# A change to a kernel

A Trainium2 kernel in raw Bass for eight cores. Each change is traced through the code before it is run; then its result is given, and at the end why.

## The inputs

From the reference program:

~~~python
kernel_name = 'mk_seq_preln_d1_jaxref_1024_a084f7'
def setup_inputs(seed: int = 0):
    np.random.seed(seed)
    _w = jnp.asarray
    def _L0_attn_setup():
        import jax, jax.numpy as jnp
        import numpy as np
        D_MODEL = 1024
        NUM_HEADS = 16
        OMEGA_0 = 30.0
        D_K = D_MODEL // NUM_HEADS
        def _siren_uniform(key, shape, fan_in, omega_0=OMEGA_0):
            bound = np.sqrt(6.0 / fan_in) / omega_0
            return jax.random.uniform(key, shape, minval=-bound, maxval=bound, dtype=jnp.float32)
        key = jax.random.key(seed)
        ks = jax.random.split(key, 9)
        B, S = (2, 2048)
        x = jax.random.normal(ks[0], (B, S, D_MODEL), dtype=jnp.float32)
        Wq = _siren_uniform(ks[1], (D_MODEL, D_MODEL), D_MODEL)
        bq = _siren_uniform(ks[2], (D_MODEL,), D_MODEL)
        Wk = _siren_uniform(ks[3], (D_MODEL, D_MODEL), D_MODEL)
        bk = _siren_uniform(ks[4], (D_MODEL,), D_MODEL)
        Wv = _siren_uniform(ks[5], (D_MODEL, D_MODEL), D_MODEL)
        bv = _siren_uniform(ks[6], (D_MODEL,), D_MODEL)
        Wo = _siren_uniform(ks[7], (D_MODEL, D_MODEL), D_MODEL)
        bo = _siren_uniform(ks[8], (D_MODEL,), D_MODEL)
        return {'x': x, 'Wq': Wq, 'bq': bq, 'Wk': Wk, 'bk': bk, 'Wv': Wv, 'bv': bv, 'Wo': Wo, 'bo': bo}
    _L0_attn_in = _L0_attn_setup()
    def _L0_ffn_setup():
        import jax, jax.numpy as jnp
        import numpy as np
        def _bitlinear(x, w_latent):
            scale = jax.lax.stop_gradient(jnp.clip(jnp.mean(jnp.abs(w_latent), axis=1, keepdims=True), 1e-05, None))
            tern = jnp.clip(jnp.round(w_latent / scale), -1.0, 1.0)
            w = w_latent + jax.lax.stop_gradient(tern - w_latent)
            return x @ (w * scale).T
        key = jax.random.key(seed)
        ks = jax.random.split(key, 6)
        dim, hidden, rank = (1024, 4096, 16)
        B, S = (4, 4096)
        x = jax.random.normal(ks[0], (B, S, dim), dtype=jnp.float32)
        w_fc = 0.02 * jax.random.normal(ks[1], (hidden, dim), dtype=jnp.float32)
        w_proj = 0.02 * jax.random.normal(ks[2], (dim, hidden), dtype=jnp.float32)
        u = 0.02 * jax.random.normal(ks[3], (hidden, rank), dtype=jnp.float32)
        v = 0.02 * jax.random.normal(ks[4], (rank, dim), dtype=jnp.float32)
        fast_b = jax.random.normal(ks[5], (rank, rank), dtype=jnp.float32)
        gate = jnp.float32(0.05)
        return {'x': x, 'fast_b': fast_b, 'w_fc': w_fc, 'w_proj': w_proj, 'u': u, 'v': v, 'gate': gate}
    _L0_ffn_in = _L0_ffn_setup()
    _d = {
        "L0_attn_x": _L0_attn_in["x"],
        "L0_attn_Wq": _L0_attn_in["Wq"],
        "L0_attn_bq": _L0_attn_in["bq"],
        "L0_attn_Wk": _L0_attn_in["Wk"],
        "L0_attn_bk": _L0_attn_in["bk"],
        "L0_attn_Wv": _L0_attn_in["Wv"],
        "L0_attn_bv": _L0_attn_in["bv"],
        "L0_attn_Wo": _L0_attn_in["Wo"],
        "L0_attn_bo": _L0_attn_in["bo"],
        "L0_ffn_fast_b": _L0_ffn_in["fast_b"],
        "L0_ffn_w_fc": _L0_ffn_in["w_fc"],
        "L0_ffn_w_proj": _L0_ffn_in["w_proj"],
        "L0_ffn_u": _L0_ffn_in["u"],
        "L0_ffn_v": _L0_ffn_in["v"],
        "L0_ffn_gate": _L0_ffn_in["gate"],
    }
    _x0 = _d["L0_attn_x"]
    _d["L0_attn_x"] = jax.random.normal(jax.random.fold_in(jax.random.key(seed), 1), (4, 4096, 1024), dtype=_x0.dtype)
    del _x0
    return _d
~~~

## The kernel

This version passes the check below. Parts that the changes do not touch are left out, as marked.

~~~python
import numpy as np
import concourse.bass as bass
import concourse.mybir as mybir
from concourse.bass_utils import run_bass_kernel_spmd
F32 = mybir.dt.float32
F16 = mybir.dt.float16
BF16 = mybir.dt.bfloat16
AF = mybir.ActivationFunctionType
ALU = mybir.AluOpType
AX = mybir.AxisListType
D, T, FF = 1024, 2048, 4096
ZS = 30.0 / 8.0
EPS = 1e-5
LAM = 65.0 * 65.0 / 64.0
CA = 64.0 / 65.0
LCA = 65.0
KF = 65.0 / 64.0
RND = 12582912.0
NG = 160
# ... lines 20 to 49 stand in the diff
def pj_wo(tt):
# ... lines 51 to 62 stand in the diff
    def din(name, shape):
        return nc.dram_tensor(name, shape, F32, kind="ExternalInput").ap()
    def dscr(name, shape, dt):
        return nc.dram_tensor(name, shape, dt, kind="Internal").ap()
    x_h = (din("x_own", [T, D]), din("x_oth", [T, D]))
    xT_h = (din("xT_own", [D, T]), din("xT_oth", [D, T]))
    wT_h = (din("wqT", [D, D]), din("wkT", [D, D]), din("wvT", [D, D]), din("woT", [D, D]))
    bq_h, bk_h = din("bq", [128, 8]), din("bk", [128, 8])
    bv_h, bo_h = din("bv", [128, D]), din("bo", [128, D])
    wfc_h, wfcT_h = din("wfc", [FF, D]), din("wfcT", [D, FF])
    wpj_h, wpjT_h = din("wproj", [D, FF]), din("wprojT", [FF, D])
    uT_h, v_h = din("uT4", [128, FF]), din("v", [16, D])
    fbT_h, gate_h = din("fbT", [16, 16]), din("gate", [128, 1])
    out_h = nc.dram_tensor("out", [T, D], F32, kind="ExternalOutput").ap()
# ... lines 77 to 81 left out
    tfc_d = dscr("tfc_d", [D, FF], BF16)
    u_d = dscr("u_d", [128, FF], BF16)
    x1_d = dscr("x1_d", [T, D], F32)
    x2_d = [dscr(f"x2_d{b}", [128, 8192], BF16) for b in range(2)]
    B0 = 16512
    def at(name, off, shape, dt):
        return nc.alloc_sbuf_tensor_at(name, shape, dt, offset=B0 + off).ap()
    def ring(name, off, n, cols, dt, size):
        return [at(f"{name}{i}", off + i * cols * size, [128, cols], dt) for i in range(n)]
# ... lines 91 to 97 stand in the diff
    TV = ring("TV", 178176, 2, 512, F32, 4)
    VHL = ring("VHL", 182272, 2, 2048, BF16, 2)
    TC = ring("TC", 190464, 2, 512, F32, 4)
    TO = ring("TO", 194560, 2, 512, BF16, 2)
# ... lines 102 to 108 stand in the diff
    BV = at("BV", 204800, [128, 1024], F32)
    KS = [at(f"KS{c}", 32768 + 8192 * c, [128, 2048], F16) for c in range(6)]
    VS = [at(f"VS{c}", 36864 + 8192 * c, [128, 2048], BF16) for c in range(6)]
    SIN = ring("SIN", 81920, 3, 3072, F32, 4)
    LO = ring("LO", 118784, 2, 3072, BF16, 2)
# ... lines 114 to 120 stand in the diff
    L2 = ring("L2_", 73728, 2, 1024, BF16, 2)
    BO = at("BO", 77824, [128, 1024], F32)
    X2T = ring("X2T", 110592, 2, 8192, BF16, 2)
    PW1 = ring("PW1_", 81920, 2, 512, F32, 4)
    PR1 = at("PR1", 86016, [128, 1024], F32)
    TFC = ring("TFC", 32768, 2, 4096, BF16, 2)
    PW2 = ring("PW2_", 0, 2, 512, F32, 4)
    PR2 = at("PR2", 4096, [128, 1024], F32)
    X1 = ring("X1_", 0, 2, 1024, F32, 4)
    SPJ = at("SPJ", 8192, [128, 1024], F32)
    RT = ring("RT", 12288, 3, 512, F32, 4)
    XVS = at("XVS", 18432, [128, 512], BF16)
    U = at("U", 20480, [128, FF], BF16)
    TPJ = (ring("TPJa", 28672, 2, 1024, BF16, 2) + ring("TPJb", 49152, 30, 1024, BF16, 2))
    R2 = at("R2", 143360, [128, 32768], BF16)
    pos = [208896]
    def small(name, cols, dt=F32, size=4):
        ap = at(name, pos[0], [128, cols], dt)
# ... lines 139 to 152 left out
    mv2 = at("mv2", pos[0], [128, 32], F32)
    sd2, rr2, nm2 = ring("st2_", pos[0] + 128, 3, 16, F32, 4)
# ... lines 155 to 165 left out
    def w_f32(i, dc, eh):
        c = dc * 1024 + eh * 512
        return W[i % 3][:, c:c + 512]
# ... lines 169 to 189 left out
        return R2[:, c:c + 512]
    def sin_hi(g, a, b):
        return SIN[g % 3].bitcast(BF16).rearrange("p (n two) -> p n two", two=2)[:, a:b, 1]
    def k_st(pc, kt, hh, half):
        c = hh * 1024 + kt % 8 * 128 + half * 64
        return KS[(4 * pc + kt // 8) % 6][:, c:c + 64]
    def v_st(pc, kt, hl, hh):
        c = kt % 8 * 256 + hl * 128 + hh * 64
# ... lines 198 to 209 stand in the diff
    s_w = [sem(f"s_w{i}") for i in range(2)]
    s_kv = [sem(f"s_kv{i}") for i in range(6)]
    s_q = [sem(f"s_q{i}") for i in range(2)]
    s_bo, s_u, s_spj = sem("s_bo"), sem("s_u"), sem("s_spj")
    s_xb = [sem(f"s_xb{i}") for i in range(3)]
    s_tfc = [sem(f"s_tfc{i}") for i in range(2)]
    s_x2ld = [sem(f"s_x2ld{i}") for i in range(2)]
    s_x1 = [sem(f"s_x1_{i}") for i in range(2)]
# ... lines 218 to 224 left out
    s_mm, s_qkt, s_qkh, s_hl = sem("s_mm"), sem("s_qkt"), sem("s_qkh"), sem("s_hl")
    s_vt, s_vhi, s_vlo = sem("s_vt"), sem("s_vhi"), sem("s_vlo")
    s_xtfree, s_mv, s_sd, s_st = sem("s_xtfree"), sem("s_mv"), sem("s_sd"), sem("s_st")
    s_xc, s_xn, s_xh, s_x2 = sem("s_xc"), sem("s_xn"), sem("s_xh"), sem("s_x2")
    s_wab, s_mx, s_mxp, s_wsc = sem("s_wab"), sem("s_mx"), sem("s_mxp"), sem("s_wsc")
# ... lines 230 to 232 left out
    s_absp, s_rp, s_tpk = sem("s_absp"), sem("s_rp"), sem("s_tpk")
    s_fvp, s_fv = sem("s_fvp"), sem("s_fv")
# ... lines 235 to 238 left out
    s_xn2, s_hi2, s_lo2 = sem("s_xn2"), sem("s_hi2"), sem("s_lo2")
    s_trh, s_trl, s_trhe, s_trle = sem("s_trh"), sem("s_trl"), sem("s_trhe"), sem("s_trle")
    s_xvp, s_xvh, s_xvs = sem("s_xvp"), sem("s_xvh"), sem("s_xvs")
    s_fc, s_rt, s_fcf = sem("s_fc"), sem("s_rt"), sem("s_fcf")
    s_r2hi, s_r2lo = sem("s_r2hi"), sem("s_r2lo")
    s_pj, s_pjf = sem("s_pj"), sem("s_pjf")
    with nc.Block() as block:
        @block.sync
# ... lines 247 to 257 stand in the diff
                    sp.wait_ge(s_x2, 4 * (q - 2))
# ... lines 259 to 278 stand in the diff
                else:
                    sp.wait_ge(s_tk, j - 1)
                k, i = j // 9, j % 9
                src = (wfcT_h[i * 128:(i + 1) * 128, k * 512:(k + 1) * 512] if i < 8
                       else uT_h[:, k * 512:(k + 1) * 512])
                sp.dma_start(out=TC[j % 2], in_=src).then_inc(s_w[j % 2], 16)
            def store_task(j):
# ... lines 286 to 290 left out
            def store_qk(g):
                b, kind, j = group(g)
                n = qk_before(g)
                sp.wait_ge(s_hl, n + 1)
                dst, c = (q_d, b * 512) if kind == "q" else (k_d, b * 512)
# ... lines 296 to 303 left out
            def load_q(u):
                if u >= 2:
                    sp.wait_ge(s_z, 32 * (u - 1))
                for part in range(2):
                    src = q_d[u // 4, :, part, (u % 4) * 512:(u % 4 + 1) * 512]
                    sp.dma_start(out=QS[u % 2][part * 64:(part + 1) * 64, :]
                                 .rearrange("p (h t) -> p h t", t=512),
                                 in_=src.rearrange("(h p) t -> p h t", p=64)).then_inc(s_q[u % 2], 16)
            def load_k(pc, p):
# ... lines 313 to 316 left out
                for part in range(2):
                    src = k_d[pc, :, part, p * 1024:(p + 1) * 1024]
                    sp.dma_start(out=KS[c % 6][part * 64:(part + 1) * 64, :]
                                 .rearrange("p (h t) -> p h t", t=1024),
                                 in_=src.rearrange("(h p) t -> p h t", p=64)).then_inc(s_kv[c % 6], 16)
            def load_v(pc, p):
                c = 4 * pc + p
                sp.dma_start(out=VS[c % 6], in_=v_d[pc, :, p * 8:(p + 1) * 8, :].rearrange("p k e -> p (k e)")
                             ).then_inc(s_kv[c % 6], 16)
            sp.dma_start(out=bqk[:, 0:8], in_=bq_h).then_inc(s_small, 16)
            sp.dma_start(out=bqk[:, 8:16], in_=bk_h).then_inc(s_small, 16)
            sp.dma_start(out=gate, in_=gate_h).then_inc(s_small, 16)
            sp.dma_start(out=fbT[0:16, :], in_=fbT_h).then_inc(s_small, 16)
            for t in range(4):
# ... lines 331 to 356 stand in the diff
                if 1 <= i <= NG and group(i - 1)[1] != "v":
                    store_qk(i - 1)
                if 2 <= i <= NG + 1 and group(i - 2)[1] == "v" and v_before(i - 2) % 2 == 1:
                    store_v(v_before(i - 2) // 2)
                for j in range(NT):
                    if i == task_slot(j) + 1:
                        store_task(j)
# ... lines 364 to 369 stand in the diff
                        sp.wait_ge(s_hlst[r], 512)
                    for r in range(2):
                        sp.wait_ge(s_vst[r], 16 * 14)
                    sp.wait_ge(s_x2, 64)
                    load_q(0)
                    for p in range(4):
                        load_k(0, p)
                        if p < 3:
                            load_v(0, p)
            for r in range(2):
                sp.wait_ge(s_vst[r], 256)
            load_v(0, 3)
            for r in range(2):
                sp.wait_ge(s_tst[r], 16 * 36)
# ... lines 384 to 403 stand in the diff
                        load_v(pc + 1, p)
                if qt == 0 and pc < 7:
# ... lines 406 to 412 stand in the diff
                                     allow_slow_non_contiguous=True).then_inc(s_rpst, 16)
            sp.wait_ge(s_rpst, 32)
            def load_pr(dst):
                sp.dma_start(out=dst, in_=rp_d.to_broadcast([128, 1024])).then_inc(s_pr, 16)
            def load_pj(j):
                f, e = PJ[j]
                if j >= 2:
                    sp.wait_ge(s_tpk, j - 1)
                buf = PW1 if j < 20 else PW2
                sp.dma_start(out=buf[j % 2], in_=wpjT_h[f * 128:(f + 1) * 128, e * 512:(e + 1) * 512]
                             ).then_inc(s_pw[j % 2], 16)
            def load_xb(tt):
# ... lines 425 to 427 left out
                sp.dma_start(out=XB[tt % 3], in_=x_h[0][tt * 128:(tt + 1) * 128, :]
# ... lines 429 to 499 left out
        def _(pe):
            def stats_rows(b):
                pe.wait_ge(s_st, b + 1)
                if b > 0:
                    pe.wait_ge(s_bc, b)
                for n in range(8):
                    last = pe.matmul(PS[6 + n // 4][:, (n % 4) * 128:(n % 4 + 1) * 128],
                                     lhsT=st[:, n:n + 1].to_broadcast([128, 128]), rhs=idnf,
                                     start=True, stop=True)
# ... lines 509 to 514 stand in the diff
                    pe.wait_ge(s_rb, 5)
                for n in range(2):
                    last = pe.matmul(PS[5][:, n * 128:(n + 1) * 128],
                                     lhsT=mx2[:, 2 * i + n:2 * i + n + 1].to_broadcast([128, 128]),
                                     rhs=idnf, start=True, stop=True)
                last.then_inc(s_mxp, 1)
# ... lines 521 to 527 stand in the diff
                    pe.wait_ge(s_wsc, 4)
                for n in range(4):
                    last = pe.matmul(PS[5][:, n * 128:(n + 1) * 128],
                                     lhsT=rfc[:, 4 * k + n:4 * k + n + 1].to_broadcast([128, 128]),
                                     rhs=idnf, start=True, stop=True)
                last.then_inc(s_rbp, 1)
# ... lines 534 to 550 stand in the diff
                    if g == rb_slot(k) + 2:
                        scale_rows(k)
                if g in MAXROWS:
                    max_rows(MAXROWS[g])
                if g >= 5:
                    if group(g - 5)[1] != "v":
                        pe.wait_ge(s_qkt, qk_before(g - 5) + 1)
# ... lines 558 to 564 stand in the diff
                    if b == 0 and kind == "v" and j < 2:
                        pe.wait_ge(s_wc, 32 + 8 * j + dc + 1)
                    if kind == "v":
                        tt, eh = j // 2, j % 2
                        x = slice(tt * 128, (tt + 1) * 128)
                        pe.matmul(PS[g % 5], lhsT=xp_h(b, dc)[:, x], rhs=w_h(2, dc, eh),
                                  start=(dc == 0), stop=False)
                        last = pe.matmul(PS[g % 5], lhsT=xp_2(b, dc)[:, x], rhs=w_l(2, dc, eh),
                                         start=False, stop=(dc == 7))
                    else:
                        i = 0 if kind == "q" else 1
# ... lines 576 to 580 left out
                last.then_inc(s_mm, 1)
            pe.wait_ge(s_qkt, SQK)
            pe.wait_ge(s_vt, SV)
            pe.wait_ge(s_fv, 1)
# ... lines 585 to 720 left out
                        for hl in range(2):
                            last = pe.matmul(PS[3 + n % 3], lhsT=r2(hl, f)[:, tt * 128:(tt + 1) * 128],
                                             rhs=TPJ[f][:, eh * 512:(eh + 1) * 512],
                                             start=(k == 0 and hl == 0), stop=(k == 31 and hl == 1))
                    last.then_inc(s_pj, 1)
        @block.vector
        def _(ve):
# ... lines 728 to 739 stand in the diff
                last = ve.bn_aggr(mv[:, 2 * t:2 * t + 2], bst[:, o:o + 12])
                if t == 3:
                    last.then_inc(s_mv, 1)
            def ln_rows(b):
                ve.wait_ge(s_sd, b + 1)
                if b > 0:
                    ve.wait_ge(s_bcp, b)
                ve.drain()
                ve.tensor_copy(out=st[:, 0:4], in_=mv.rearrange("p (t j) -> p t j", j=2)[:, :, 0])
                ve.reciprocal(st[:, 4:8], sd).then_inc(s_st, 1)
# ... lines 750 to 756 left out
            def ln_mul(b, dc):
                if b > 0:
                    ve.wait_ge(s_xc, 8 * (b - 1) + dc + 1)
                ve.tensor_tensor(xt(b, dc), xt(b, dc), BC[:, 512:1024], ALU.mult).then_inc(s_xn, 1)
            def ln_x2(b, dc):
                ve.wait_ge(s_xh, 8 * b + dc + 1)
                ve.scalar_tensor_tensor(xp_2(b, dc), xp_h(b, dc), -CA, xt(b, dc),
                                        ALU.mult, ALU.add).then_inc(s_x2, 1)
            def w_max3(p):
                ve.wait_ge(s_wl[3][p], 16)
                ve.tensor_reduce(mxp[:, 8 + p:9 + p], W[0][:, p * 2048:(p + 1) * 2048],
                                 AX.X, ALU.max, apply_absolute_value=True)
            def w_max_all(i):
                if i < 3:
                    ve.wait_ge(s_wab, 8 * i + 8)
                c, n = 8 * (i % 2), 8 if i < 3 else 4
                ve.drain()
                ve.tensor_reduce(mx2[:, 2 * i:2 * i + 1], mxp[:, c:c + n], AX.X, ALU.max)
                if i < 2:
                    if i == 0:
                        ve.wait_ge(s_small, 64)
                    last = ve.tensor_reduce(mx2[:, 2 * i + 1:2 * i + 2], bqk[:, 8 * i:8 * i + 8],
                                            AX.X, ALU.max, apply_absolute_value=True)
                elif i == 2:
                    ve.wait_ge(s_bv, 16)
                    last = ve.tensor_reduce(mx2[:, 5:6], BV, AX.X, ALU.max, apply_absolute_value=True)
                else:
                    last = ve.memset(mx2[:, 7:8], 0.0)
                last.then_inc(s_mx, 1)
            def w_scales(i):
# ... lines 787 to 816 left out
                last.then_inc(s_wsc, 1)
                ve.drain()
            def conv(c):
                i, eh, dc = c // 16, c % 16 // 8, c % 8
                w = TC[c % 2] if c < 48 else CT
                ve.wait_ge(s_t1, c + 1)
                ve.tensor_scalar(w_h(i, dc, eh), w, 1.0 / LAM, 0.0, ALU.mult, ALU.add)
                ve.drain()
                ve.scalar_tensor_tensor(w_l(i, dc, eh), w_h(i, dc, eh), -LCA, w,
                                        ALU.mult, ALU.add).then_inc(s_wc, 1)
            def fv_task():
# ... lines 828 to 836 left out
                ve.tensor_tensor(o3[:, :, 96:112], f3, o3[:, :, 0:16], ALU.subtract).then_inc(s_fv, 1)
# ... lines 838 to 845 left out
            def scales_pj():
                ve.wait_ge(s_absp, 32)
                ve.tensor_reduce(spj[:, 0:8], spj_p.rearrange("p (r c) -> p r c", c=4), AX.X, ALU.add)
                ve.drain()
                ve.tensor_scalar(spj[:, 0:8], spj[:, 0:8], 1e-5, 0.0, ALU.max, ALU.add)
                ve.drain()
                ve.reciprocal(spj[:, 8:16], spj[:, 0:8]).then_inc(s_rp, 1)
# ... lines 853 to 882 left out
            def qk_low(g):
                n = qk_before(g)
# ... lines 885 to 888 left out
            def evict_v(g):
                n = v_before(g)
                ve.wait_ge(s_mm, g + 1)
# ... lines 892 to 897 left out
            bn_tile(0, 0)
            bn_tile(0, 1)
            bn_tile(0, 2)
            bn_tile(0, 3)
            ln_rows(0)
            for dc in range(8):
                ln_center0(dc)
# ... lines 905 to 913 stand in the diff
                b, kind, j = group(i)
                if kind == "v":
# ... lines 916 to 936 stand in the diff
                        ln_x2(c, r - 6)
                    if 4 <= r <= 11:
                        ln_mul(c, r - 4)
                for k in range(8):
                    if i == sc_slot(k):
                        scales_fc(k)
                for j in range(NT):
# ... lines 944 to 952 left out
                ve.wait_ge(s_sin, min(3 * g + 3, 1024))
                if g >= 2:
                    ve.wait_ge(s_pv, 3 * g - 3)
                ve.tensor_tensor(LO[g % 2][:, 0:n], SIN[g % 3][:, 0:n], sin_hi(g, 0, n),
                                 ALU.subtract).then_inc(s_lo, 1)
            for g in range(342):
                lo(g)
# ... lines 960 to 967 stand in the diff
                    w = 2 * tt + eh
                    x = XB[tt % 3][:, eh * 512:(eh + 1) * 512]
                    ve.wait_ge(s_wo, w + 1)
                    if eh == 0:
                        ve.wait_ge(s_xbb, tt + 1)
                    ve.scalar_tensor_tensor(x, PS[w % 4], gam, x, ALU.mult, ALU.add).then_inc(s_wev, 1)
                ve.drain()
# ... lines 975 to 1039 left out
                    x = X1[tt % 2][:, eh * 512:(eh + 1) * 512]
                    ve.tensor_tensor(x, p, x, ALU.add).then_inc(s_pjf, 1)
        @block.scalar
        def _(ac):
            def ln_sqrt(b):
                ac.wait_ge(s_mv, b + 1)
                ac.activation(out=sd, in_=mv.rearrange("p (t j) -> p t j", j=2)[:, :, 1], func=AF.Sqrt,
                              bias=eps, scale=1.0).then_inc(s_sd, 1)
# ... lines 1048 to 1054 stand in the diff
                i, eh, dc = c // 16, c % 16 // 8, c % 8
                if c % 16 == 0:
                    ac.wait_ge(s_wsc, i + 1)
                if c >= 2:
                    ac.wait_ge(s_wc, c - 1 if c < 48 else c)
                ac.activation(out=TC[c % 2] if c < 48 else CT, in_=w_f32(i, dc, eh), func=AF.Identity,
                              scale=lom(i)).then_inc(s_t1, 1)
            def bc_rows(b):
                ac.wait_ge(s_bcp, b + 1)
                if b > 0:
                    ac.wait_ge(s_xn, 8 * b)
                ac.activation(out=BC, in_=PSA[:, 3072:4096], func=AF.Identity, scale=1.0).then_inc(s_bc, 1)
            def rb_rows(k):
                ac.wait_ge(s_rbp, k + 1)
                if k > 0:
                    ac.wait_ge(s_tk, 9 * k)
                ac.activation(out=RB, in_=PS[5], func=AF.Identity, scale=1.0).then_inc(s_rb, 1)
            def abs_sum(n):
                ac.wait_ge(s_nat, 16 * (n + 1))
# ... lines 1074 to 1081 stand in the diff
                n, w = qk_before(g), 0 if kind == "q" else 1
                ac.wait_ge(s_mm, g + 1)
                if n >= 2:
                    ac.wait_ge(s_hl, n - 1)
                ac.activation(out=TQ[n % 2], in_=PS[g % 5], func=AF.Identity,
                              bias=beta[:, 8 * w + j:8 * w + j + 1], scale=alpha(w)).then_inc(s_qkt, 1)
                if n >= 3:
                    ac.wait_ge(s_hlst[n % 3], 16 * (n // 3))
                ac.wait_ge(s_qkt, n + 1)
                ac.activation(out=HL[n % 3][:, 0:512], in_=TQ[n % 2], func=AF.Identity,
                              scale=1.0 / LAM if kind == "q" else 1.0).then_inc(s_qkh, 1)
            def v_high(n):
# ... lines 1094 to 1096 left out
                ac.activation(out=vhl(n // 2, n % 2, 0),
                              in_=TV[n % 2].rearrange("p (c e) -> p c e", e=128),
                              func=AF.Identity, scale=1.0).then_inc(s_vhi, 1)
            def w_abs(i, p):
                if p % 2 == 0:
                    ac.wait_ge(s_wl[i][p // 2], 16)
                if i == 2:
                    ac.wait_ge(s_mx, 1)
                if i > 0 or p > 0:
                    ac.wait_ge(s_wab, 8 * i + p)
                c = 8 * (i % 2) + p
                ac.activation(out=WAB, in_=W[i][:, p * 1024:(p + 1) * 1024], func=AF.Abs, scale=1.0,
                              accum_out=mxp[:, c:c + 1]).then_inc(s_wab, 1)
            ac.wait_ge(s_eps, 1)
            ac.activation(out=misc[:, 6:7], in_=eps, func=AF.Sqrt, scale=1.0)
            ln_sqrt(0)
            bc_rows(0)
            for dc in range(8):
                ln_h(0, dc)
                if dc >= 3:
# ... lines 1117 to 1123 stand in the diff
                if kind != "v":
# ... lines 1125 to 1136 stand in the diff
                    if r == 2:
                        bc_rows(c)
                    if 5 <= r <= 12:
                        ln_h(c, r - 5)
                for k in range(8):
                    if i == rb_slot(k):
                        rb_rows(k)
# ... lines 1144 to 1149 stand in the diff
                if u > 0:
                    ac.wait_ge(s_o, u)
                ac.activation(out=TA, in_=PS[6 + u % 2], func=AF.Identity,
                              scale=2.0 ** -12).then_inc(s_oev, 1)
                ac.wait_ge(s_oev, u + 1)
                ac.activation(out=o_t(pc, 0, qt * 512, 512), in_=TA, func=AF.Identity,
                              scale=1.0).then_inc(s_ohi, 1)
            v_high(63)
            for s in range(1024):
                ac.wait_ge(s_z, s + 1)
                if s >= 9 and s % 3 == 0:
                    ac.wait_ge(s_lo, s // 3 - 2)
# ... lines 1162 to 1169 stand in the diff
            def tr_hi(tt):
                slot = tt // 4 % 2
                x = slice((tt % 4) * 128, (tt % 4 + 1) * 128)
                ac.wait_ge(s_trh, tt + 1)
                if tt == 8 or tt == 12:
                    ac.wait_ge(s_x2st[slot], 16)
                o = X2T[slot][:, 0:4096].rearrange("p (c t) -> p c t", t=512)[:, :, x]
                ac.activation(out=o, in_=PS[4].bitcast(BF16).rearrange("p (c t) -> p c t", t=128),
                              func=AF.Identity, scale=1.0).then_inc(s_trhe, 1)
            for tt in range(16):
                x = slice(tt, tt + 1)
                ac.wait_ge(s_mv2, tt + 1)
                ac.activation(out=sd2[:, x], in_=mv2[:, 2 * tt + 1:2 * tt + 2], func=AF.Sqrt, bias=eps,
                              scale=1.0).then_inc(s_sd2, 1)
# ... lines 1184 to 1188 left out
                ac.activation(out=XN[tt % 2], in_=XB[tt % 3], func=AF.Identity, bias=nm2[:, x],
                              scale=rr2[:, x]).then_inc(s_xn2, 1)
# ... lines 1191 to 1193 left out
                ac.activation(out=H2[tt % 2], in_=XN[tt % 2], func=AF.Identity,
                              scale=1.0).then_inc(s_hi2, 1)
            tr_hi(13)
            def r2_hi(c):
                f = c % 32
                ac.wait_ge(s_fcf, c + 1)
                ac.activation(out=r2(0, f), in_=RT[c % 3], func=AF.Identity, scale=1.0).then_inc(s_r2hi, 1)
            for nb in range(4):
# ... lines 1202 to 1205 left out
                ac.activation(out=XVS[0:112, :], in_=PS[6][0:112, :], func=AF.Identity,
                              scale=1.0).then_inc(s_xvh, 1)
                for f in range(32):
# ... lines 1209 to 1212 left out
                    ac.activation(out=RT[c % 3], in_=PS[c % 3], func=AF.Relu,
                                  scale=sfc2[:, f:f + 1]).then_inc(s_rt, 1)
# ... lines 1215 to 1219 left out
        @block.gpsimd
        def _(gp):
            gp.wait_ge(s_ones, 1)
            gp.affine_select(idnf, ONES, [[1, 128]], ALU.is_equal, 0.0, channel_multiplier=-1)
            gp.drain()
            gp.tensor_copy(out=idn, in_=idnf).then_inc(s_idn, 1)
            def center(b, dc):
                q = 2 * b + dc // 4
# ... lines 1228 to 1236 stand in the diff
                if kind == "v":
                    n = v_before(i)
                    gp.wait_ge(s_vhi, n + 1)
                    gp.tensor_tensor(vhl(n // 2, n % 2, 1), TV[n % 2].rearrange("p (c e) -> p c e", e=128),
                                     vhl(n // 2, n % 2, 0), ALU.subtract).then_inc(s_vlo, 1)
            def lo2(tt):
                gp.wait_ge(s_hi2, tt + 1)
                if tt >= 2:
# ... lines 1245 to 1255 left out
def kernel(L0_attn_x, L0_attn_Wq, L0_attn_bq, L0_attn_Wk, L0_attn_bk, L0_attn_Wv,
# ... lines 1257 to 1266 left out
    uT4 = np.zeros((128, FF), dtype=np.float32)
# ... lines 1268 to 1280 left out
    for c in range(8):
# ... lines 1282 to 1286 left out
        in_maps.append(m)
# ... lines 1288 to 1293 left out
~~~

## The check

Each version is built for the chip and then run in the instruction-level simulator with its race detector on. The run must end, and the outputs must be finite and agree with the reference within bounds. A version can fail by a data race, a semaphore race, a deadlock, NaN or inf, wrong values, a read of memory that it has not written, or a refusal by the build. The simulator fills memory that was never written with NaN and refuses most reads of bytes that still belong to an earlier tile. The race detector takes semaphore waits and drains, with what follows from them, as order. Queue order serves between TensorE's matmuls and transposes, except in the row-tile case below; on another engine it does not order a compute instruction's write after an earlier compute instruction's read, whatever the distance. It also counts as data races, when nothing orders them, two engines on one PSUM bank and 32-partition quadrant, reads included; two matmuls from different row tiles of one tiling mode into one bank and quadrant; and two Pool instructions in which different Q7 cores both read or both write the same 16 partitions, the cores being counted from each operand's start partition. A wait on an engine's compute instruction covers its earlier compute instructions. Most reads of SBUF or PSUM bytes last written under another tensor's name are refused, padding included.

## Change 1, to the kernel above

~~~diff
--- before.py
+++ after.py
@@ -20,30 +20,30 @@
 NT = 72
 NP = 64
 SQK, SV = 96, 64
-def g0(b):
-    return 24 * b if b < 4 else 96 + 16 * (b - 4)
+GROUPS = [(b, kind, j) for kind, b in (("q", 0), ("q", 1), ("k", 0), ("v", 0), ("k", 1), ("v", 1))
+          for j in range(8)]
+GROUPS += [(b, kind, j) for b in range(2, 8) for kind in ("qkv" if b < 4 else "kv") for j in range(8)]
+VCOUNT = [sum(kind == "v" for b, kind, j in GROUPS[:g]) for g in range(NG + 1)]
+FIRST_OF = [[g for g in range(NG) if GROUPS[g][0] == b][0] for b in range(8)]
+END_OF = [[g for g in range(NG) if GROUPS[g][0] == b][-1] + 1 for b in range(8)]
 def group(g):
-    if g < 96:
-        b, r = g // 24, g % 24
-        return (b, "q", r) if r < 8 else (b, "k", r - 8) if r < 16 else (b, "v", r - 16)
-    b, r = 4 + (g - 96) // 16, (g - 96) % 16
-    return (b, "k", r) if r < 8 else (b, "v", r - 8)
+    return GROUPS[g]
 def qk_before(g):
-    if g < 96:
-        return 16 * (g // 24) + min(g % 24, 16)
-    return 64 + 8 * ((g - 96) // 16) + min((g - 96) % 16, 8)
+    return g - VCOUNT[g]
 def v_before(g):
-    return g - qk_before(g)
+    return VCOUNT[g]
 def ln_slot(b):
-    return 9 if b == 1 else g0(b - 1) - 3
+    return 29 if b == 2 else FIRST_OF[b - 1] - 3
 def nat_slot(n):
-    return 11 + 4 * n
+    return 17 + 15 * n // 4
+def natp_slot(n):
+    return nat_slot(n) + 2
 def sc_slot(k):
     return nat_slot(4 * k + 3) + 1
 def rb_slot(k):
-    return 28 + 16 * k
+    return 33 + 15 * k
 def task_slot(j):
-    return 29 + 16 * (j // 9) + 16 * (j % 9) // 9
+    return 34 + 15 * (j // 9) + 15 * (j % 9) // 9
 PJ = [(f, e) for f in range(31, 21, -1) for e in range(2)]
 PJ += [(f, e) for f in (0, 1, 18, 19, 20, 21, 16, 17, *range(2, 16)) for e in range(2)]
 FIRST = [*range(22, 30), *(f for f, e in PJ[20:] if e == 0), 30, 31]
@@ -51,12 +51,17 @@
     return 20 * tt // 16
 def pj_fc(f):
     return 20 + 44 * f // 32
-CONV = {0: (8, 12), 1: (12, 16), 5: (16, 20), 6: (20, 24)}
-CONV.update({7 + q: (24 + 3 * q, 27 + 3 * q) for q in range(8)})
-CONV.update({100 + 3 * q: (48 + q, 49 + q) for q in range(16)})
-WABS = {1: (1, 0), 2: (1, 1), 4: (2, 0), 5: (2, 1)}
-WSC = {4: 1, 7: 2, 97: 3}
-MAXROWS = {5: 1, 8: 2, 101: 3}
+CONV = {0: [8, 9, 10, 11], 1: [12, 13, 14, 15]}
+for q in range(8):
+    CONV[8 + q] = [16 + 2 * q, 17 + 2 * q]
+for q in range(8):
+    CONV[14 + q] = CONV.get(14 + q, []) + [32 + 2 * q, 33 + 2 * q]
+for q in range(16):
+    CONV[105 + 3 * q] = [48 + q]
+WABS = {1: (1, 0), 2: (1, 2), 3: (1, 4), 4: (1, 6), 6: (2, 0), 7: (2, 2), 8: (2, 4), 9: (2, 6)}
+WALL = {5: 1, 10: 2, 100: 3}
+MAXROWS = {10: 1, 15: 2, 107: 3}
+WSC = {7: 1, 13: 2, 104: 3}
 ORDER = (2, 3, 0, 1)
 def build_nc():
     nc = bass.Bass("TRN2", target_bir_lowering=False)
@@ -91,7 +96,8 @@
     W = ring("W", 0, 3, 8192, F32, 4)
     XP = ring("XP", 98304, 2, 8192, F16, 2)
     XT = ring("XT", 131072, 3, 2048, F32, 4)
-    XTOK = ring("XTOK", 155648, 2, 1024, F32, 4)
+    XTOK = at("XTOK", 155648, [128, 1024], F32)
+    NATP = at("NATP", 159744, [128, 1024], F32)
     BC = at("BC", 163840, [128, 1024], F32)
     TQ = ring("TQ", 167936, 2, 512, F32, 4)
     HL = ring("HL", 172032, 3, 1024, F16, 2)
@@ -102,7 +108,7 @@
     WAB = at("WAB", 194560, [128, 1024], BF16)
     RB = at("RB", 196608, [128, 512], F32)
     CT = at("CT", 198656, [128, 512], F32)
-    XTOK0 = ring("XTOK0_", 65536, 2, 1024, F32, 4)
+    XTOK0 = ring("XTOK0_", 65536, 7, 1024, F32, 4)
     NAT = at("NAT", 200704, [128, 1024], F32)
     FT = at("FT", 196608, [128, 128], F32)
     ONES = at("ONES", 182272, [128, 128], F32)
@@ -114,7 +120,6 @@
     QS = ring("QS", 131072, 2, 1024, F16, 2)
     TA = at("TA", 135168, [128, 512], F32)
     O = at("O", 143360, [128, 32768], F16)
-    NATP = ring("NATP", 200704, 2, 1024, F32, 4)
     XB = ring("XB", 49152, 3, 1024, F32, 4)
     XN = ring("XN", 61440, 2, 1024, F32, 4)
     H2 = ring("H2_", 69632, 2, 1024, BF16, 2)
@@ -198,12 +203,11 @@
         return VS[(4 * pc + kt // 8) % 6][:, c:c + 64]
     sem = nc.alloc_semaphore
     s_small, s_bv, s_v = sem("s_small"), sem("s_bv"), sem("s_v")
-    s_xtok = [sem(f"s_xtok{i}") for i in range(2)]
-    s_xtok0 = [sem(f"s_xtok0_{i}") for i in range(2)]
+    s_xtok, s_xtok0 = sem("s_xtok"), [sem(f"s_xtok0_{i}") for i in range(7)]
     s_xT = [sem(f"s_xT{i}") for i in range(3)]
     s_wl = [[sem(f"s_wl{i}_{p}") for p in range(4)] for i in range(4)]
     s_nat, s_rpst = sem("s_nat"), sem("s_rpst")
-    s_natp = [sem(f"s_natp{i}") for i in range(2)]
+    s_natp = sem("s_natp")
     s_rbp, s_rb = sem("s_rbp"), sem("s_rb")
     s_pw = [sem(f"s_pw{i}") for i in range(2)]
     s_pr = sem("s_pr")
@@ -247,11 +251,14 @@
         def _(sp):
             def load_xtok(b, t):
                 n = 4 * b + t
-                if n >= 4:
-                    sp.wait_ge(s_xtfree, n - 1)
                 r = (b % 4) * 512 + t * 128
-                buf, done = (XTOK0, s_xtok0) if n in (2, 3) else (XTOK, s_xtok)
-                sp.dma_start(out=buf[n % 2], in_=x_h[b // 4][r:r + 128, :]).then_inc(done[n % 2], 16)
+                if 1 <= n < 8:
+                    buf, done = XTOK0[n - 1], s_xtok0[n - 1]
+                else:
+                    buf, done = XTOK, s_xtok
+                    if n >= 8:
+                        sp.wait_ge(s_xtfree, n)
+                sp.dma_start(out=buf, in_=x_h[b // 4][r:r + 128, :]).then_inc(done, 16)
             def load_xT(b, hf):
                 q = 2 * b + hf
                 if q >= 3:
@@ -259,20 +266,23 @@
                 src = xT_h[b // 4][hf * 512:(hf + 1) * 512, (b % 4) * 512:(b % 4 + 1) * 512]
                 sp.dma_start(out=XT[q % 3].rearrange("p (c t) -> p c t", t=512),
                              in_=src.rearrange("(c p) t -> p c t", p=128)).then_inc(s_xT[q % 3], 16)
-            def load_w(i):
-                if i == 2:
-                    sp.wait_ge(s_xtfree, 4)
-                for p in range(4):
-                    src = wT_h[i][p * 256:(p + 1) * 256, :]
-                    sp.dma_start(out=W[i % 3][:, p * 2048:(p + 1) * 2048]
-                                 .rearrange("p (c e) -> p c e", e=1024),
-                                 in_=src.rearrange("(c p) e -> p c e", p=128)).then_inc(s_wl[i][p], 16)
+            def load_w(i, p):
+                src = wT_h[i][p * 256:(p + 1) * 256, :]
+                sp.dma_start(out=W[i % 3][:, p * 2048:(p + 1) * 2048]
+                             .rearrange("p (c e) -> p c e", e=1024),
+                             in_=src.rearrange("(c p) e -> p c e", p=128)).then_inc(s_wl[i][p], 16)
             def load_nat(n):
                 if n == 0:
                     sp.wait_ge(s_fvp, 1)
                 else:
                     sp.wait_ge(s_abs, n)
                 sp.dma_start(out=NAT, in_=wfc_h[n * 128:(n + 1) * 128, :]).then_inc(s_nat, 16)
+            def load_natp(n):
+                if n > 0:
+                    sp.wait_ge(s_absp, n)
+                r, c = n // 4, n % 4
+                sp.dma_start(out=NATP, in_=wpj_h[r * 128:(r + 1) * 128, c * 1024:(c + 1) * 1024]
+                             ).then_inc(s_natp, 16)
             def load_task(j):
                 if j < 2:
                     sp.wait_ge(s_wc, 47 + j)
@@ -331,26 +341,33 @@
                 load_xtok(0, t)
             load_xT(0, 0)
             load_xT(0, 1)
-            load_w(0)
+            for p in range(4):
+                load_w(0, p)
+            for t in range(4):
+                load_xtok(1, t)
+            load_xT(1, 0)
             sp.dma_start(out=BV, in_=bv_h).then_inc(s_bv, 16)
             sp.dma_start(out=NAT[0:16, :], in_=v_h).then_inc(s_v, 16)
-            load_w(1)
-            load_w(2)
+            load_xT(1, 1)
+            for p in range(4):
+                load_w(1, p)
+            sp.wait_ge(s_xtfree, 8)
+            for p in range(4):
+                load_w(2, p)
             for i in range(NG + 4):
-                for b in range(1, 8):
+                for b in range(2, 8):
                     s0 = ln_slot(b)
-                    if i == max(s0 - 12, 0):
-                        load_xtok(b, 0)
-                        load_xtok(b, 1)
+                    for t in range(4):
+                        if i == s0 - 16 + 3 * t:
+                            load_xtok(b, t)
                     if i == s0 - 6:
-                        load_xtok(b, 2)
-                        load_xtok(b, 3)
                         load_xT(b, 0)
                     if i == s0 - 5:
                         load_xT(b, 1)
-                if i == 82:
-                    sp.wait_ge(s_mm, 80)
-                    load_w(3)
+                for p in range(4):
+                    if i == 82 + 4 * p:
+                        sp.wait_ge(s_mm, 80)
+                        load_w(3, p)
                 for j in range(NT):
                     if i == task_slot(j) - 2:
                         load_task(j)
@@ -364,6 +381,8 @@
                 for n in range(32):
                     if i == nat_slot(n) - 3:
                         load_nat(n)
+                    if i == natp_slot(n) - 3:
+                        load_natp(n)
                 if i == 154:
                     sp.wait_ge(s_mm, 152)
                     for r in range(3):
@@ -384,20 +403,11 @@
             sp.wait_ge(s_abs, 32)
             sp.wait_ge(s_wc, 64)
             sp.wait_ge(s_mm, NG)
-            def load_natp(n):
-                if n >= 2:
-                    sp.wait_ge(s_absp, n - 1)
-                r, c = n // 4, n % 4
-                sp.dma_start(out=NATP[n % 2], in_=wpj_h[r * 128:(r + 1) * 128, c * 1024:(c + 1) * 1024]
-                             ).then_inc(s_natp[n % 2], 16)
             load_q(1)
             for u in range(32):
                 pc, qt = u // 4, u % 4
                 if 1 <= u < 31:
                     load_q(u + 1)
-                if u < 16:
-                    load_natp(2 * u)
-                    load_natp(2 * u + 1)
                 if qt == 3 and pc < 7:
                     for p in (2, 3):
                         load_k(pc + 1, p)
@@ -406,7 +416,7 @@
                     for p in (0, 1):
                         load_k(pc + 1, p)
                         load_v(pc + 1, p)
-                if u == 17:
+                if u == 1:
                     sp.wait_ge(s_rp, 1)
                     for src, dst in ((spj[:, 0:8], spj_d), (spj[:, 8:16], rp_d)):
                         sp.dma_start(out=dst.rearrange("o (c p) -> p (o c)", p=128), in_=src,
@@ -509,6 +519,8 @@
                 last.then_inc(s_bcp, 1)
             def max_rows(i):
                 pe.wait_ge(s_mx, i + 1)
+                if i == 1:
+                    pe.wait_ge(s_fv, 1)
                 if i == 2:
                     pe.wait_ge(s_wsc, 2)
                 if i == 3:
@@ -521,7 +533,7 @@
             def scale_rows(k):
                 pe.wait_ge(s_rs, k + 1)
                 if k == 0:
-                    pe.wait_ge(s_fv, 1)
+                    pe.wait_ge(s_wsc, 3)
                 else:
                     pe.wait_ge(s_rb, k)
                 if k == 5:
@@ -534,17 +546,18 @@
             pe.wait_ge(s_idn, 1)
             stats_rows(0)
             max_rows(0)
+            stats_rows(1)
             for g in range(NG):
                 b, kind, j = group(g)
-                if g == 10:
+                if g == 3:
                     pe.wait_ge(s_v, 16)
-                    pe.wait_ge(s_wsc, 3)
+                    pe.wait_ge(s_wsc, 1)
                     for dc in range(8):
                         last = pe.matmul(PS[5][:, dc * 16:(dc + 1) * 16],
                                          lhsT=NAT[0:16, dc * 128:(dc + 1) * 128],
                                          rhs=fbT[0:16, :], start=True, stop=True)
                     last.then_inc(s_fvp, 1)
-                for c in range(1, 8):
+                for c in range(2, 8):
                     if g == ln_slot(c) + 3:
                         stats_rows(c)
                 for k in range(8):
@@ -558,7 +571,7 @@
                     else:
                         pe.wait_ge(s_vt, v_before(g - 5) + 1)
                 for dc in range(8):
-                    if g == g0(b):
+                    if g == FIRST_OF[b]:
                         pe.wait_ge(s_x2, 8 * b + dc + 1)
                     if b == 0 and kind != "v" and j % 4 == 0:
                         pe.wait_ge(s_wc, (0 if kind == "q" else 16) + 2 * j + dc + 1)
@@ -728,12 +741,12 @@
             def bn_tile(b, t):
                 n = 4 * b + t
                 o = (t % 2) * 12
-                if n in (2, 3):
-                    x = XTOK0[n % 2]
-                    ve.wait_ge(s_xtok0[n % 2], 16)
+                if 1 <= n < 8:
+                    x = XTOK0[n - 1]
+                    ve.wait_ge(s_xtok0[n - 1], 16)
                 else:
-                    x = XTOK[n % 2]
-                    ve.wait_ge(s_xtok[n % 2], 16 * (n // 2 + (1 if n < 2 else 0)))
+                    x = XTOK
+                    ve.wait_ge(s_xtok, 16 * (1 if n == 0 else n - 6))
                 ve.bn_stats(bst[:, o:o + 6], x[:, 0:512])
                 ve.bn_stats(bst[:, o + 6:o + 12], x[:, 512:1024]).then_inc(s_xtfree, 1)
                 ve.drain()
@@ -905,9 +918,12 @@
                 ln_mul(0, dc)
                 if dc > 0:
                     ln_x2(0, dc - 1)
+            ln_x2(0, 7)
+            for t in range(4):
+                bn_tile(1, t)
             w_max_all(0)
-            ln_x2(0, 7)
             w_scales(0)
+            ln_rows(1)
             for c in range(8):
                 conv(c)
             for i in range(NG):
@@ -916,21 +932,28 @@
                     evict_v(i)
                 if i > 0 and group(i - 1)[1] != "v":
                     qk_low(i - 1)
-                for c in range(*CONV.get(i, (0, 0))):
+                for c in CONV.get(i, ()):
                     conv(c)
                 if i in WSC:
                     w_scales(WSC[i])
-                if 86 <= i < 90:
-                    w_max3(i - 86)
-                if i in (2, 5, 90):
-                    w_max_all({2: 1, 5: 2, 90: 3}[i])
-                if i == 12:
+                if i == 3:
                     fv_task()
-                for c in range(1, 8):
+                if i % 4 == 3 and 87 <= i < 103:
+                    w_max3((i - 87) // 4)
+                if i in WALL:
+                    w_max_all(WALL[i])
+                if i < 4:
+                    ln_mul(1, 2 * i)
+                    ln_mul(1, 2 * i + 1)
+                if 2 <= i < 6:
+                    ln_x2(1, 2 * i - 4)
+                    ln_x2(1, 2 * i - 3)
+                if i == 158:
+                    scales_pj()
+                for c in range(2, 8):
                     r = i - ln_slot(c)
-                    if r in (-8, -5):
-                        bn_tile(c, 2 * (r + 8) // 3)
-                        bn_tile(c, 2 * (r + 8) // 3 + 1)
+                    if r in (-14, -11, -8, -5):
+                        bn_tile(c, (r + 14) // 3)
                     if r == -3:
                         ln_rows(c)
                     if 6 <= r <= 13:
@@ -960,8 +983,6 @@
                 for s in range(3 * g, 3 * g + 3):
                     if s % 32 == 16 and s > 32:
                         o_lo(s // 32 - 1)
-                if g == 176:
-                    scales_pj()
             o_lo(31)
             def wo_evict(tt):
                 for eh in range(2):
@@ -1048,7 +1069,7 @@
             def ln_h(b, dc):
                 ac.wait_ge(s_xn, 8 * b + dc + 1)
                 if dc == 0 and b >= 2:
-                    ac.wait_ge(s_mm, g0(b - 1))
+                    ac.wait_ge(s_mm, END_OF[b - 2])
                 ac.activation(out=xp_h(b, dc), in_=xt(b, dc), func=AF.Identity,
                               scale=1.0).then_inc(s_xh, 1)
             def conv(c):
@@ -1074,8 +1095,8 @@
                 ac.activation(out=NAT, in_=NAT, func=AF.Abs, scale=1.0 / D,
                               accum_out=sfc_m[:, n:n + 1]).then_inc(s_abs, 1)
             def abs_sum_p(n):
-                ac.wait_ge(s_natp[n % 2], 16 * (n // 2 + 1))
-                ac.activation(out=NATP[n % 2], in_=NATP[n % 2], func=AF.Abs, scale=1.0 / FF,
+                ac.wait_ge(s_natp, 16 * (n + 1))
+                ac.activation(out=NATP, in_=NATP, func=AF.Abs, scale=1.0 / FF,
                               accum_out=spj_p[:, n:n + 1]).then_inc(s_absp, 1)
             def evict_qk(g):
                 kind, j = group(g)[1:]
@@ -1117,7 +1138,11 @@
                     w_abs(0, dc - 3)
             for p in range(5, 8):
                 w_abs(0, p)
-            for c in range(8):
+            ln_sqrt(1)
+            for c in range(4):
+                conv(c)
+            bc_rows(1)
+            for c in range(4, 8):
                 conv(c)
             for i in range(NG):
                 b, kind, j = group(i)
@@ -1125,12 +1150,15 @@
                     evict_qk(i)
                 if i > 0 and group(i - 1)[1] == "v":
                     v_high(v_before(i - 1))
-                for p in range(8):
-                    if i in WABS and p // 4 == WABS[i][1]:
-                        w_abs(WABS[i][0], p)
-                for c in range(*CONV.get(i, (0, 0))):
+                if i in WABS:
+                    w_abs(WABS[i][0], WABS[i][1])
+                    w_abs(WABS[i][0], WABS[i][1] + 1)
+                if 1 <= i < 5:
+                    ln_h(1, 2 * i - 2)
+                    ln_h(1, 2 * i - 1)
+                for c in CONV.get(i, ()):
                     conv(c)
-                for c in range(1, 8):
+                for c in range(2, 8):
                     r = i - ln_slot(c)
                     if r == -4:
                         ln_sqrt(c)
@@ -1144,6 +1172,8 @@
                 for n in range(32):
                     if i == nat_slot(n):
                         abs_sum(n)
+                    if i == natp_slot(n):
+                        abs_sum_p(n)
             def o_hi(u):
                 pc, qt = u // 4, u % 4
                 ac.wait_ge(s_pv, 32 * (u + 1))
@@ -1162,8 +1192,6 @@
                 ac.activation(out=SIN[s // 3 % 3][:, (s % 3) * 1024:(s % 3 + 1) * 1024],
                               in_=PSA[:, (s % 3) * 1024:(s % 3 + 1) * 1024], func=AF.Sin,
                               scale=zsc).then_inc(s_sin, 1)
-                if s < 512 and s % 16 == 12:
-                    abs_sum_p(s // 16)
                 if s % 32 == 13 and s > 32:
                     o_hi(s // 32 - 1)
             o_hi(31)
@@ -1228,9 +1256,11 @@
                 gp.wait_ge(s_bc, b + 1)
                 gp.wait_ge(s_xT[q % 3], 16 * (q // 3 + 1))
                 gp.tensor_tensor(xt(b, dc), xt(b, dc), BC[:, 0:512], ALU.subtract).then_inc(s_xc, 1)
+            for dc in range(8):
+                center(1, dc)
             for i in range(NG):
                 b, kind, j = group(i)
-                for c in range(1, 8):
+                for c in range(2, 8):
                     r = i - ln_slot(c)
                     if 3 <= r <= 10:
                         center(c, r - 3)
~~~

### Trace

1. The hunks, in order.
- Group order becomes the list GROUPS, with VCOUNT, FIRST_OF and END_OF; the slot functions move (ln, nat, natp, sc, rb, task).
- CONV holds lists; WABS, WALL, MAXROWS and WSC are retimed.
- XTOK becomes one buffer at 155648, NATP one at 159744, and XTOK0 a ring of 7 at 65536; the old NATP ring goes.
- s_xtok and s_natp become single semaphores, and s_xtok0 becomes seven.
- Sync: load_xtok, load_w(i, p) and load_natp change, the preamble loads block 1 early, and the natp loads leave the attention loop.
- PE: max_rows(1) waits s_fv, scale_rows(0) waits s_wsc, stats_rows(1) is early, and the fv matmuls (bank 5) move from g=10 to g=3.
- Vector, Scalar and Pool: block 1 LayerNorm moves early, conv follows the new lists, and abs_sum_p and scales_pj move into the projection loop.

2. Group order. GROUPS gives q0 0-7, q1 8-15, k0 16-23, v0 24-31, k1 32-39, v1 40-47, q2 48-55, k2 56-63, v2 64-71, q3 from 72, b4 from 96. FIRST_OF is 0, 8, 48, 72, 96, 112, and so on; END_OF[0] = 32, END_OF[1] = 48, END_OF[2] = 72. Does `ac.wait_ge(s_mm, END_OF[b - 2])` protect XP[b % 2]? For b=2, ln_h starts at i = 29+5 = 34 and waits 32, the last read of block 0. For b=3 it starts at i=50 and waits 48. Both hold, and both counts are reachable at those slots.

3. Buffers. XTOK0 covers 65536 to 94208, inside W[2] (65536 to 98304). W[2] is loaded after `sp.wait_ge(s_xtfree, 8)`, which means tiles 0 to 7 have been read. XTOK ends at 159744, where NATP starts; NATP ends at 163840, where BC starts. XTOK itself takes n=0 and then n≥8: load n=8 waits s_xtfree 8, and bn_tile(8) waits 16·2 = 32. n=9 waits 9, meaning tile 8 was read. The counts agree, and the single semaphore never has two loads in flight.

4. NATP. load_natp(n) waits s_absp n, and abs_sum_p(n) waits 16(n+1), so loads and reads alternate. The last slot is natp_slot(31) = 17+116+2 = 135. O (143360 to 208896) later covers NATP. scales_pj at Vector i=158 waits s_absp 32 before evict_v(159), whose s_vt the PE awaits with `pe.wait_ge(s_vt, SV)`; o_hi follows through s_pv. That reuse is ordered.

5. Preamble dependencies. Sync stops at load_xT(1, 1), q=3, on s_x2 ≥ 4. This needs ln_x2(0,3) on Vector, whose inputs (x tiles, XT) were issued earlier. ACT's ln_sqrt(1) needs s_mv 2 from bn_tile(1,3), which precedes w_max_all(0). PE: stats_rows(0), max_rows(0) on s_mx 1, stats_rows(1) on s_st 2 and s_bc 1. Vector runs ln_rows(1) before its convs. ACT does conv 0-3 with s_wsc 1, then bc_rows(1) on s_bcp 2 and s_xn 8. No cycle appears.

6. Block 1 LayerNorm. Vector ln_mul(1, 2i) at i=0..3 needs s_xc from Pool, which has s_bc 2 from ACT's preamble. ACT ln_h at i=1 uses dc 0 and 1, multiplied at Vector i=0. Vector ln_x2 at i=2 uses those two. PE g=8 wants s_x2 up to 16, reached at Vector i=5. These close.

7. Bank 5 and the scales. At g=3 the fv matmuls wait s_wsc 1, after w_scales(0); max_rows(1) at g=10 waits s_fv 1. w_scales(1) at Vector i=7 presumably awaits max_rows(1) (its body is left out). PE reaches g=10 after g=9, which needs s_qkt 5, from ACT i=4, which in turn needs Vector only to i=3. Likewise w_scales(2) at i=13 against max_rows at g=15: PE g=14 needs the eviction of g=9, already past. So both engines reach i=14.

8. The conv order. `CONV[8 + q] = [16 + 2 * q, 17 + 2 * q]` gives i=8: 16, 17; i=13: 26, 27; i=14: 28, 29; i=15: 30, 31. The next loop, `CONV[14 + q] = CONV.get(14 + q, []) + [32 + 2 * q, 33 + 2 * q]`, starts at the same i=14. So CONV[14] = [28, 29, 32, 33] and CONV[15] = [30, 31, 34, 35]. Both engines iterate these lists as written. Are the semaphore thresholds position-based or index-based? ACT: `ac.wait_ge(s_wc, c - 1 if c < 48 else c)`; Vector: `ve.wait_ge(s_t1, c + 1)`. Both use c as the count of convs done, so they need ascending order without gaps.

9. The run at i=14. Convs 0 to 7 ran in the preamble, 8 to 15 at i=0 and 1, 16 to 27 at i=8 to 13, then 28 and 29. That is 30 calls, so s_t1 = 30 and s_wc = 30. ACT's next call is conv(32). It waits s_wsc 3 (given at Vector i=13), then s_wc ≥ 31, before its activation and its s_t1 increment. Vector's next call is conv(32), which waits s_t1 ≥ 33 before it can raise s_wc.

10. Can anything else raise either count? The printed code increments s_t1 only in ACT's conv and s_wc only in Vector's conv. ACT sits at s_wc 30 of 31 and Vector at s_t1 30 of 33. PE then stalls for evictions from ACT. Convs 30 and 31, which would supply missing counts, lie at i=15, behind the blocked calls. The engine queues are in order on ACT and Vector (the Trainium skill's tensor-engine page calls them strict FIFO), so no later call can pass.

11. Remaining places, briefly. The 105+3q convs 48 to 63 are in order. The w_max3 slots at 87, 91, 95 and 99 precede w_max_all(3) at 100. Sync's W[0] reload at i=82 waits s_mm 80, past q3's last group 79. None of these is reached.

12. Weighing. No race was found before i=14; memory reuse and bank 5 are held by waits. The stall of steps 8 to 10 depends on no timing: ACT waits for a 31st s_wc, and Vector for a 33rd s_t1, each withheld by the other. The forecast is a deadlock in the projection loop at i=14.

Verdict before the run: it deadlocks (chance of passing: 3 in 100).

### Result

The version deadlocked.

~~~text
DeadlockException: Deadlock detected!
simulate(): machine quiescent with 5 timeline(s) still parked — deadlock:
  Core 0: ACT waits for DVE, DVE waits for ACT.
  Core 0: ACT is stuck at I-27199 (EventSemaphore, just before kernel.py:1081): s_wc (Sem197) is 30 and must be >= 31. DVE I-23132 (TensorScalarPtr, kernel.py:838) would add 1, but comes 3 instructions after I-23129, where DVE is stuck; 33 more instructions would add to it.
  Core 0: DVE is stuck at I-23129 (EventSemaphore, just before kernel.py:836): s_t1 (Sem196) is 30 and must be >= 33. ACT I-27200 (Activation, kernel.py:1081) would add 1, but comes 1 instruction after I-27199, where ACT is stuck; 33 more instructions would add to it.
  Core 0: PL is stuck at I-31580 (EventSemaphore, just before kernel.py:1270): s_vhi (Sem182) is 0 and must be >= 1. ACT I-27300 (Activation, kernel.py:1118) would add 1, but comes 101 instructions after I-27199, where ACT is stuck; 63 more instructions would add to it.
  Core 0: SP is stuck at I-253 (EventSemaphore, just before kernel.py:306): s_hl (Sem180) is 14 and must be >= 15. DVE I-23138 (TensorScalarPtr, kernel.py:899) would add 1, but comes 9 instructions after I-23129, where DVE is stuck; 81 more instructions would add to it.
  Core 0: PE is stuck at I-1971 (EventSemaphore, just before kernel.py:590): s_qkt (Sem178) is 15 and must be >= 16. ACT I-27205 (Activation, kernel.py:1107) would add 1, but comes 6 instructions after I-27199, where ACT is stuck; 80 more instructions would add to it.
~~~

## Trying a fix

Steps 8 to 10 found it: ACT is parked on s_wc 30 of 31 and DVE on s_t1 30 of 33, both in conv(32). With the waits left as they are, a repair must keep c ascending; starting the second CONV loop at slot 16 restores that, while the waits stay exact.

~~~diff
--- before.py
+++ after.py
@@ -56,5 +56,5 @@
     CONV[8 + q] = [16 + 2 * q, 17 + 2 * q]
 for q in range(8):
-    CONV[14 + q] = CONV.get(14 + q, []) + [32 + 2 * q, 33 + 2 * q]
+    CONV[16 + q] = [32 + 2 * q, 33 + 2 * q]
 for q in range(16):
     CONV[105 + 3 * q] = [48 + q]
~~~

Slots 8 to 15 now run convs 16 to 31 and slots 16 to 23 run 32 to 47, so both counts rise in order. The PE asks for s_wc 40 at g=24 and 48 at g=25, supplied by Vector slots 19 and 23, and the first task load comes at sync slot 32. The main risk is a fault beyond slot 14 that the deadlock hid, in the retimed single buffers or left-out waits. Chance of passing: 84 in 100.

The patched version passed the check.

The pass confirms that ascending order removes the stall and that the later slots run through; the patched version was not run on a chip. The patch cures the fault: no wait was removed or lowered, and with each conv issued at the place its index names, both waits can be met. It gives up the early start of convs 32 to 47, now in slots 16 to 23 instead of 14 to 21. Spreading 16 to 47 in ascending order over slots 8 to 21 would likely keep that range, as long as conv 32 comes no earlier than slot 14, since ACT waits there for the s_wsc count that Vector gives at the end of slot 13. No hunk was tested alone.

## Why change 1 failed

The deciding rule comes from the code: both conv waits use the index c as a count, so convs have to be issued in ascending order without gaps on ACT and Vector. In the base kernel the CONV ranges ascended with the slot, and that order is what protected these lines.

A chip would hang too: the waits can never be met, and the skill's hang page lists unsatisfiable semaphore waits as a cause (not run).

The trace in hindsight. The forecast of a deadlock at i=14 was right, and steps 8 to 10 decided it. Step 7 guessed at a left-out body ("presumably awaits max_rows(1)"), and step 4's s_pv link also rests on left-out lines. The first result settles that the preamble and the slots before i=14 run through, as steps 5 to 7 held. What lies behind the stall in step 11 was reached only by the patched version, whose pass agrees with that step.

To carry over. When a change rebuilds a schedule table, print the merged order and check it against every wait that uses the item's index as a semaphore count. Such a wait is exact only where the item's place in the issue order equals its index. An item issued before its place can wait for a count that never comes, and one issued after it can have its wait met too early.
